# A change to a kernel

A Trainium2 kernel in raw Bass. Each change is traced through the code before it is run; then its result is given, and at the end why.

## The inputs

From the reference program:

~~~python
kernel_name = 'mk_sandwich_d1_jaxref_r4_f5bb2b'
~~~

The reference program's inputs, by name, type and shape:

~~~text
L0_attn_x: float32 [8, 512, 256]
L0_attn_Wqk_t: float32 [256, 256]
L0_attn_Wv_t: float32 [256, 256]
L0_attn_Wo_t: float32 [256, 256]
L0_attn_tau_t: float32 [16, 1, 1]
L0_attn_Wqk_c: float32 [256, 256]
L0_attn_Wv_c: float32 [256, 256]
L0_attn_Wo_c: float32 [256, 256]
L0_attn_tau_c: float32 [8, 1, 1]
L0_attn_ln1_w: float32 [256]
L0_attn_ln1_b: float32 [256]
L0_attn_ln2_w: float32 [256]
L0_attn_ln2_b: float32 [256]
L0_attn_gamma1: float32 [256]
L0_attn_gamma2: float32 [256]
L0_ffn_w_router: float32 [256, 8]
L0_ffn_w1: float32 [8, 256, 1024]
L0_ffn_b1: float32 [8, 1024]
L0_ffn_w2: float32 [8, 1024, 256]
L0_ffn_b2: float32 [8, 256]
~~~

## The kernel

This version passes the check below. Parts that the changes do not touch are left out, as marked.

~~~python
import math
import struct
from contextlib import ExitStack
import numpy as np
import concourse.bass as bass
from concourse import mybir
B, N, D = 8, 512, 256
H, DH = 16, 16
CH, CDH = 8, 32
NE, HID = 8, 1024
EPS = 1e-5
P = 128
C = N // P
KC = D // P
TOK = B * N
SUB = 256
HALVES = SUB // P
SUBTILES = (2 * TOK + NE * (SUB - 1)) // SUB
# ... lines 19 to 24 left out
ROW = D + 4
W1ROW = (D + 1) * HID // P
W2ROW = HID * D // P + D
GROUPS = H // 4
SETS = 2 * GROUPS
UNITS = 4 * SETS
KA = 102
PRE_USES, POST_USES, LATE_USES = 7, 18, 4
# ... lines 33 to 39 stand in the diff
                      ("iota8", 4 * NE), ("region", 4 * NE), ("token", B * C), ("steps", NE * STEPS_E),
                      ("before", VE * VE), ("regions", VE), ("expert_steps", VE), ("unit", SUBTILES),
# ... lines 42 to 46 left out
VEC = {}
_at = 0
for _name, _width in [("gamma1", D), ("gamma2", D), ("tau_t", H), ("tau_c", 2), ("ln1_w", KC), ("ln1_b", KC),
                      ("ln2_w", KC), ("ln2_b", KC), ("router", KC * NE)]:
# ... lines 51 to 61 stand in the diff
    do.update(own)
    def body(b, par, att=True, early=False, pre=False, post=False, late=False, first=False):
        for pos in range(2 * SETS):
            if att:
                do["att"](b, par, pos, first)
# ... lines 67 to 83 left out
    do["drain"](B - 1, 1)
    body(B, 0, att=False, post=True, late=True)
    body(B + 1, 1, att=False, late=True)
def at_least(eng, sem, value):
    if not isinstance(value, int) or value > 0:
        eng.wait_ge(sem, value)
def wait_alone(eng, sem, value, spare):
    eng.wait_ge(sem, value)
    eng.sem_inc(spare, 1)
class Chain:
    def __init__(self, eng, sem, per):
        self.eng, self.sem, self.per, self.n, self.b = eng, sem, per, 0, 0
# ... lines 96 to 98 left out
    def at(self, b):
        assert self.n in (0, self.per), (self.n, self.per)
        self.b, self.n = b, 0
    def wait(self, spare=None):
        self.eng.wait_ge(self.sem, self.b * self.per + self.n)
        if spare is not None:
            self.eng.sem_inc(spare, 1)
def program(nc, x, weights, vecs, consts, experts1, experts2, out):
    f32, bf16, i32, u32 = mybir.dt.float32, mybir.dt.bfloat16, mybir.dt.int32, mybir.dt.uint32
    ACT, ALU, AX = mybir.ActivationFunctionType, mybir.AluOpType, mybir.AxisListType
    ds = bass.ds
    IND = bass.IndirectOffsetOnAxis
    qs = nc.dram_tensor("q_parts", (KC, 3, DH, H // KC, N), bf16, kind="Internal").ap()
    ns = nc.dram_tensor("norm_parts", (3, H, N), bf16, kind="Internal").ap()
    rows = nc.dram_tensor("expert_rows", (NE * TOK, ROW), f32, kind="Internal").ap()
    ys = nc.dram_tensor("choice_rows", (2 * TOK + SUBTILES * SUB, D), f32, kind="Internal").ap()
    outer = ExitStack()
    with outer:
# ... lines 117 to 120 left out
        sb, _, sem = make(outer)
        alone = sem("alone")
        X = sb("X", [P, B * C, D], f32)
        KT = sb("KT", [P, NCONST], f32)
        COUNT = sb("COUNT", [P, C + 1, NE], f32)
# ... lines 126 to 143 left out
        def stats(v, chain, src, st, mv, var, signal):
            v.sem_inc(alone, 1)
            for c in range(C):
                chain.did(v.bn_stats(st[:, c, :], src(c)))
            chain.wait(alone)
            for c in range(C):
                chain.did(v.bn_aggr(mv[:, c, :], st[:, c, :]))
            chain.wait()
            v.tensor_scalar_add(var, mv[:, :, 1], EPS).then_inc(signal, 1)
        STATS = 2 * C
        mix = ExitStack()
        with mix:
# ... lines 156 to 163 left out
            SM = sb("SM", [P, 4, 2, C], f32)
            Z1 = sb("Z1", [P, C, D], f32)
            XT = sb("XT", [P, KC, N], f32)
            QF = sb("QF", [P, KC, N], f32)
            QR = sb("QR", [P, KC, N], f32)
            QP = sb("QP", [P, KC, 3, N], bf16)
# ... lines 170 to 172 left out
            OPA = sb("OPA", [KA, 2, 8 * N], bf16)
            OPB = sb("OPB", [KA, 2, 8 * N], bf16)
            VA = sb("VA", [P, 2, C, H, 32], f32)
            E = sb("E", [P, 2, 4, 2, N], f32)
            OT = sb("OT", [P, GROUPS, N], f32)
            ON = sb("ON", [P, C, D], f32)
            REC = sb("REC", [P, C, H], f32)
            OTN = sb("OTN", [P, KC, N], f32)
            ST2 = sb("ST2", [P, C, 6], f32)
# ... lines 182 to 188 stand in the diff
            LX = sb("LX", [P, 2, CDH], f32)
            LS = sb("LS", [P, 4, 2], f32)
            AT = sb("AT", [P, 2, P], f32)
# ... lines 192 to 194 left out
            ZERO = sb("ZERO", [P, C * ROW], f32)
# ... lines 196 to 202 left out
            PX = sb("PX", [P, 2, C, NE], f32)
# ... lines 204 to 208 left out
            PA = pb("PA", [P, N], f32)
# ... lines 210 to 214 left out
            setup_done, setup_pool, early_links = sem("setup_done"), sem("setup_pool"), sem("early_links")
            pre_links, post_links = sem("pre_links"), sem("post_links")
            z1_ready, rs_ready = sem("z1_ready"), sem("rs_ready")
            qf_ready, sq_ready, qp_ready, np_ready = sem("qf_ready"), sem("sq_ready"), sem("qp_ready"), sem("np_ready")
            pre_full, pre_free = sem("pre_full"), sem("pre_free")
            post_full = sem("post_full")
# ... lines 221 to 227 stand in the diff
                                                              sem("lx_ready"), sem("at_ready"))
            mb_ready, we_ready, z3_ready, z3t_ready = sem("mb_ready"), sem("we_ready"), sem("z3_ready"), sem("z3t_ready")
            lg_ready, pr_ready, oh_ready, slot_ready = sem("lg_ready"), sem("pr_ready"), sem("oh_ready"), sem("slot_ready")
            table_links = sem("table_links")
            rows_clear, x1_ready, x1_links = sem("rows_clear"), sem("x1_ready"), sem("x1_links")
            half_ready = sem("half_ready")
            sent, rows_free = sem("sent"), sem("rows_free")
            HALF = sb("HALF", [P, 2, C], f32)
            WARM = sb("WARM", [P, C], f32)
            var1_ready, root1_ready = sem("var1_ready"), sem("root1_ready")
# ... lines 238 to 257 stand in the diff
                return PA[:, :]
            block = mix.enter_context(nc.Block())
            @block.sync
            def _(sp):
                xv = x.rearrange("(b p c) e -> b p c e", p=P, c=C)
                sp.dma_start(X[:, 0:C, :], xv[0]).then_inc(x_loaded, 16)
                sp.dma_start(VV[:, :], vecs).then_inc(v_loaded, 16)
                sp.dma_start(KT[:, :], consts).then_inc(v_loaded, 16)
                sp.dma_start(W[:, :, :, :], weights.rearrange("p (w k n) -> p w k n", w=6, k=KC)).then_inc(w_loaded, 16)
                for b in range(1, B):
                    sp.dma_start(X[:, C * b:C * b + C, :], xv[b]).then_inc(x_rest, 16)
# ... lines 269 to 297 stand in the diff
                    store_norms(b)
                    load(b, 0)
                do["sq"] = sq
                schedule(sp, do)
            @block.gpsimd
            def _(pool):
                g = nc.gpsimd
                pool.sem_inc(rows_free, 1)
                two_ones = struct.unpack("<f", struct.pack("<I", 0x3F803F80))[0]
# ... lines 307 to 321 stand in the diff
                        pool.wait_ge(qf_ready, KC * b + m + 1)
                        g.tensor_tensor(SQ[:, m, :], QF[:, m, :], QF[:, m, :], ALU.mult).then_inc(sq_ready, 1)
                    return step
                do["qk0"], do["qk1"] = qk(0), qk(1)
                def residual(b, par):
# ... lines 327 to 329 left out
                    g.tensor_copy(mus, MU[:, ds(C * b, C)]).then_inc(x1_links, 1)
                    g.tensor_copy(rss, RS[:, ds(C * b, C)]).then_inc(x1_links, 1)
# ... lines 332 to 338 left out
                def prefix(b, par):
                    pool.wait_ge(rows_clear, 16 * (b + 1))
                    wait_alone(pool, slot_ready, b + 1, alone)
                    for c in range(C):
                        for k in range(2):
                            g.indirect_dma_start(out=rows, out_offset=IND(ap=SLOT[:, k, c:c + 1], axis=0),
                                                 in_=PAY[:, c, :], in_offset=None).then_inc(sent, 16)
                    pool.wait_ge(sent, 16 * 2 * C * (b + 1))
                    pool.sem_inc(rows_free, 1)
# ... lines 348 to 354 stand in the diff
                        rest_of_setup()
                do["norm1"] = norm1
                def root(b, n):
                    pool.wait_ge(var2_ready, 3 * b + n + 1)
                    g.tensor_tensor(SM2[:, 3, :], SM2[:, 0, :], HALF[:, 0, :], ALU.pow).then_inc(root2_ready, 1)
                def proj(b, par):
                    root(b, 0)
# ... lines 362 to 369 stand in the diff
                a = nc.scalar
# ... lines 371 to 374 left out
                def take(b, j):
                    act.wait_ge(pre_full, PRE_USES * b + j + 1)
# ... lines 377 to 381 left out
                def xt(k):
                    def step(b, par):
                        take(b, k)
                        affine(XT[:, k, :], bank(b, k), vec("ln1_w")[:, k:k + 1], vec("ln1_b")[:, k:k + 1]).then_inc(pre_free, 1)
                    return step
                do["xt0"], do["xt1"] = xt(0), xt(1)
                def qk(m):
                    def step(b, par):
                        take(b, 2 + m)
# ... lines 391 to 397 stand in the diff
                do["qk0"], do["qk1"] = qk(0), qk(1)
                def vv(i):
                    def step(b, par):
                        take(b, 5 + i)
                        at_least(act, pv_done, SETS * (b - 1))
                        if isinstance(b, int) and b == 0:
                            act.wait_ge(setup_pool, 6)
                        a.copy(VA[:, par, 2 * i:2 * i + 2, :, 0:DH],
                               PA[:, :].rearrange("p (c h d) -> p c h d", c=2, h=H)).then_inc(pre_free, 1)
                    return step
                do["v0"], do["v1"] = vv(0), vv(1)
                def sq(b, par):
# ... lines 410 to 417 stand in the diff
                        a.copy(OTN[:, m, :], takep(b, 4 + m)).then_inc(post_free[m], 1)
                do["ontok"] = ontok
                def x2t(b, par):
                    for k in range(KC):
                        affine(X2T[:, k, :], takep(b, 8 + k), vec("ln2_w")[:, k:k + 1], vec("ln2_b")[:, k:k + 1]
                               ).then_inc(post_free[k], 1)
                do["x2t"] = x2t
                def qkc(b, par):
# ... lines 426 to 428 left out
                do["qkc"] = qkc
                def mixc(b, par):
                    a.copy(MB[:, :, :], takep(b, 14).rearrange("p (k e) -> p k e", k=2)).then_inc(post_free[0], 1)
                do["mix"] = mixc
                def weff(b, par):
# ... lines 434 to 445 stand in the diff
                    if first and pos == 0:
                        act.wait_ge(setup_done, 1)
                    if pos % 2 == 0:
                        at_least(act, pv_done, SETS * b + s - 1)
# ... lines 450 to 456 left out
                def evacuate(b, g):
                    act.wait_ge(pv_done, SETS * b + 2 * g + 2)
                    if g == 0:
                        at_least(act, post_full, POST_USES * (b - 1) + C)
                    a.copy(OT[:, g, :], PO[:, :]).then_inc(po_read, 1)
# ... lines 462 to 468 left out
                do["drain"] = lambda b, par: evacuate(b, GROUPS - 1)
                def soft_c(b, par):
                    act.wait_ge(l_ready, b + 1)
                    for k in range(2):
                        a.activation(LX[:, k, :], L[:, k, :], ACT.Exp, bias=LS[:, 1, k:k + 1],
# ... lines 474 to 480 stand in the diff
            @block.vector
            def _(dve):
# ... lines 483 to 489 stand in the diff
                    v.tensor_scalar_mul(vec("tau_t"), vec("tau_t"), 2.0 / math.sqrt(DH))
                    v.tensor_scalar_mul(vec("tau_c"), vec("tau_c"), 2.0 / math.sqrt(N))
# ... lines 492 to 496 left out
                    dve.wait_ge(setup_pool, 6)
                early = Chain(dve, early_links, 2 * C + 2)
                pre = Chain(dve, pre_links, 2 * KC + 3)
                post = Chain(dve, post_links, 3 * STATS + 2 * C + 10)
                late = Chain(dve, late_links, 3 * C + 15)
                def take(b, j):
                    dve.wait_ge(pre_full, PRE_USES * b + j + 1)
# ... lines 504 to 506 left out
                def xs(b, c, n=1):
                    return X[:, ds(C * b + c, n), :]
                do = {}
                def norm1(b, par):
                    early.at(b)
                    if isinstance(b, int) and b == 0:
# ... lines 513 to 519 stand in the diff
                    early.wait(alone)
                    for c in range(C):
                        early.did(v.bn_aggr(MV[:, c, :], ST[:, c, :]))
                    early.wait()
                    early.did(v.tensor_scalar_add(var[:, 0, :], MV[:, :, 1], EPS))
# ... lines 525 to 530 stand in the diff
                        i = v.tensor_scalar(Z1[:, c:c + 1, :], xs(b, c), MV[:, c, 0:1], r[:, 1, c:c + 1],
                                            ALU.subtract, ALU.mult)
                    i.then_inc(z1_ready, 1)
# ... lines 534 to 540 stand in the diff
                            pre.at(b)
                        dve.wait_ge(pre_free, PRE_USES * b + 3 + m)
                        pre.did(v.tensor_tensor(QR[:, m, :], QF[:, m, :], QP[:, m, 0, :], ALU.subtract))
                        pre.wait()
                        pre.did(v.tensor_copy(QP[:, m, 1, :], QR[:, m, :]))
# ... lines 546 to 552 stand in the diff
                    dve.wait_ge(pre_free, PRE_USES * b + 5)
                    pre.did(v.tensor_copy(NP[:, 0, :], NF[:, 0, :]))
# ... lines 555 to 561 left out
                def untok(half):
                    def step(b, par):
                        if half == 0:
                            post.at(b)
                        for c in (2 * half, 2 * half + 1):
                            ps = takep(b, c).rearrange("p (h e) -> p h e", e=32)
                            post.did(v.reciprocal(REC[:, c, :], ps[:, :, DH]))
                            post.wait()
                            v.tensor_tensor(ON[:, c, :].rearrange("p (h e) -> p h e", e=DH), ps[:, :, 0:DH],
# ... lines 571 to 581 stand in the diff
                    for i in range(2):
                        v.tensor_tensor(X1[:, 2 * i:2 * i + 2, :], takep(b, 6 + i).rearrange("p (c e) -> p c e", c=2),
# ... lines 584 to 594 stand in the diff
                    v.tensor_tensor(DG[:, :, :], GS[:, :, :], const("ident").unsqueeze(1).to_broadcast([P, 2, P]),
                                    ALU.mult).then_inc(dg_ready, 1)
                do["gram"] = gram
                def dist(b, par):
                    ps = takep(b, 13)[:, 0:2 * P].rearrange("p (k e) -> p k e", k=2)
# ... lines 600 to 606 left out
                    post.wait()
                    for k in range(2):
                        post.did(v.tensor_scalar_mul(L[:, k, :], L[:, k, :], vec("tau_c")[:, k:k + 1]))
                    post.wait()
                    post.did(v.reduce_max(LS[:, 0, :], L[:, :, :], AX.X))
                    post.wait()
                    v.tensor_scalar_mul(LS[:, 1, :], LS[:, 0, :], -1.0).then_inc(l_ready, 1)
                do["dist"] = dist
                def mixc(b, par):
                    dve.wait_ge(lx_ready, 2 * b + 2)
                    post.did(v.reciprocal(LS[:, 3, :], LS[:, 2, :]))
                    post.wait()
                    for k in range(2):
                        post.did(v.tensor_scalar_mul(LX[:, k, :], LX[:, k, :], LS[:, 3, k:k + 1]))
                    post.wait()
# ... lines 622 to 626 left out
                def chan(b, par):
                    for i in range(2):
                        v.tensor_tensor(X1[:, 2 * i:2 * i + 2, :], takep(b, 16 + i).rearrange("p (c e) -> p c e", c=2),
# ... lines 630 to 653 stand in the diff
                    dve.wait_ge(late_free, LATE_USES * b + 3)
# ... lines 655 to 661 stand in the diff
                    late.did(v.reciprocal(R4[:, 2, :], R4[:, 1, :]))
                    late.wait()
                    late.did(v.tensor_tensor(PR[:, :, :], PR[:, :, :], bc(R4[:, 2, :]), ALU.mult))
                    late.wait(alone)
                    for c in range(C):
                        late.did(v.max(TOP[:, c, :], PR[:, c, :]))
                    late.wait(alone)
                    for c in range(C):
                        late.did(v.max_index(TI[:, c, :], TOP[:, c, :], PR[:, c, :]))
                    late.wait()
                    late.did(v.tensor_copy(TF[:, :, 0:2], TI[:, :, 0:2]))
                    late.wait()
                    iota = const("iota8").rearrange("p (c e) -> p c e", e=NE)
                    for k in range(2):
                        late.did(v.tensor_tensor(OH[:, k, :, :], iota, bc(TF[:, :, k]), ALU.is_equal))
                    late.did(v.tensor_copy(PAY[:, :, D:D + 2], TOP[:, :, 0:2]))
# ... lines 678 to 687 stand in the diff
                        late.did(v.tensor_tensor(COUNT[:, c + 1, :], COUNT[:, c, :], PX[:, 1, c, :], ALU.add))
                        late.wait()
                    late.did(v.tensor_tensor(RK[:, 0, :, :], COUNT[:, 0:C, :], PX[:, 0, :, :], ALU.add))
                    late.wait()
                    late.did(v.tensor_copy(COUNT[:, 0, :], COUNT[:, C, :]))
# ... lines 693 to 706 left out
            def _(pe):
# ... lines 708 to 710 left out
                def give(b, j):
                    if isinstance(b, int) and b == 0 and j < 4:
# ... lines 713 to 729 stand in the diff
                do = {}
                def pv(b, par, s, jc):
                    g, jp = s // 2, s % 2
                    if jc == 0:
                        pe.wait_ge(e_ready, UNITS * b + 4 * s + 4)
                        if s == 0:
                            pe.wait_ge(pre_free, PRE_USES * (b + 1))
# ... lines 737 to 741 left out
                    if jc == 1:
                        i.then_inc(pv_done, 1)
# ... lines 744 to 751 stand in the diff
                        at_least(pe, e_ready, UNITS * b + u - 1)
                        hh = (4 * (s // 2) + h) % 8
                        for jc in range(2):
                            key = hh * N + (2 * (s % 2) + jc) * P
                            ins = t.matmul(PS[:, u % 2, jc, :], OPA[0:KA, m, key:key + P], OPB[0:KA, m, hh * N:hh * N + N],
# ... lines 757 to 769 left out
                def xt(k):
                    def step(b, par):
                        pe.wait_ge(z1_ready, b + 1)
                        ps = give(b, k)
# ... lines 774 to 778 left out
                def qk(m):
                    def step(b, par):
                        ps = give(b, 2 + m)
                        if isinstance(b, int) and b == 0:
                            pe.wait_ge(w_loaded, 16)
                        for k in range(KC):
                            i = t.matmul(ps[:, :], W[:, wqk, k, m * P:m * P + P], XT[:, k, :], start=(k == 0), stop=(k == KC - 1))
                        i.then_inc(pre_full, 1)
                    return step
                do["qk0"], do["qk1"] = qk(0), qk(1)
                def sq(b, par):
                    ps = give(b, 4)
                    for m in range(KC):
                        pe.wait_ge(sq_ready, KC * b + m + 1)
# ... lines 793 to 795 left out
                def vv(i):
                    def step(b, par):
                        ps = give(b, 5 + i)
# ... lines 799 to 806 left out
                def untok(half):
                    def step(b, par):
                        pe.wait_ge(po_read, GROUPS * (b + 1))
                        for c in (2 * half, 2 * half + 1):
                            ps = givep(b, c)
# ... lines 812 to 816 left out
                def ontok(b, par):
                    emptied(pe, b, 2)
                    emptied(pe, b, 3)
                    for m in range(KC):
                        ps = givep(b, 4 + m)
# ... lines 822 to 825 left out
                def rows_times(b, j, lhs, rhs):
                    for i in range(2):
                        ps = givep(b, j + i)
# ... lines 829 to 834 left out
                def proj(b, par):
# ... lines 836 to 841 left out
                def x2t(b, par):
                    pe.wait_ge(z2_ready, b + 1)
                    for k in range(KC):
                        ps = givep(b, 8 + k)
# ... lines 846 to 849 left out
                def qkc(b, par):
# ... lines 851 to 854 left out
                def gram(b, par):
                    emptied(pe, b, 10)
                    emptied(pe, b, 11)
                    ps = givep(b, 12)
# ... lines 859 to 864 left out
                def dist(b, par):
                    pe.wait_ge(dg_ready, b + 1)
                    ps = givep(b, 13)
# ... lines 868 to 872 left out
                def mixc(b, par):
                    pe.wait_ge(at_ready, b + 1)
                    ps = givep(b, 14)
# ... lines 876 to 879 left out
                def weff(b, par):
                    emptied(pe, b, 14)
                    ps = givep(b, 15)
# ... lines 883 to 888 left out
                def chan(b, par):
# ... lines 890 to 892 left out
                def z3t(b, par):
                    pe.wait_ge(z3_ready, b + 1)
                    for k in range(KC):
                        ps = give_late(b, k)
# ... lines 897 to 900 left out
                def logits(b, par):
                    pe.wait_ge(late_free, LATE_USES * b + KC)
                    ps = give_late(b, 2)
# ... lines 904 to 909 left out
                def prefix(b, par):
                    pe.wait_ge(oh_ready, b + 1)
                    ps = give_late(b, 3)
                    sel = OH[:, 2, :, :].rearrange("p c e -> p (c e)")
                    t.matmul(ps[:, 0:C * NE], const("lower"), sel, start=True, stop=True)
                    t.matmul(ps[:, C * NE:2 * C * NE], const("ones"), sel, start=True, stop=True).then_inc(late_full, 1)
# ... lines 916 to 929 left out
def fill_tables(nc, dve, table_links, COUNT, const, free, tables):
    v, ALU, AX = nc.vector, mybir.AluOpType, mybir.AxisListType
    RI, WI, OK, DUMP, FE = tables
    S, at = SUBTILES, [0]
# ... lines 934 to 989 left out
    first, limit, expert, row = chosen[:, 0, :], chosen[:, 1, :], chosen[:, 2, :], take(S, HALVES)
# ... lines 991 to 1005 left out
def stage2(nc, make, tables, const, alone, rows, ys, experts1, experts2):
# ... lines 1007 to 1015 left out
    WIDE = 2 * SUB
# ... lines 1017 to 1019 left out
    with ctx:
        sb, pb, sem = make(ctx)
# ... lines 1022 to 1061 left out
        def _(sp):
            for t in range(NUNITS):
                row = nc.sync.value_load(WI[0:1, t:t + 1], min_val=0, max_val=(NE - 1) * P)
                if t >= 2:
                    sp.wait_ge(b1_ready, t - 1)
                    sp.wait_ge(w1_lo, PIECES * (t - 1))
                sp.dma_start(WG1[:, t % 2, :], experts1[bass.ds(row, P), :]).then_inc(w1_loaded[t % 2], 16)
                if t >= 2:
                    sp.wait_ge(b2_ready, t - 1)
                    sp.wait_ge(w2_lo, PIECES * (t - 1))
                sp.dma_start(WG2[:, t % 2, :], experts2[bass.ds(row, P), :]).then_inc(w2_loaded[t % 2], 16)
        @block.gpsimd
        def _(pool):
# ... lines 1075 to 1089 left out
            def weigh_bias(t):
# ... lines 1091 to 1093 left out
                g.tensor_tensor(BW[:, 0:n, :], WG2[:, t % 2, HC * D:].unsqueeze(1).to_broadcast([P, n, D]),
                                G[:, t % 2, 0:n].unsqueeze(2).to_broadcast([P, n, D]), ALU.mult).then_inc(b2_ready, 1)
# ... lines 1096 to 1107 left out
        def _(act):
            a = nc.scalar
            def prepare(t):
# ... lines 1111 to 1113 left out
                a.copy(XP[:, 0, :, 0:width(t)], PT[:, :, 0:width(t)]).then_inc(x_hi, 1)
                act.wait_ge(w1_loaded[t % 2], 16 * (t // 2 + 1))
                a.copy(B1[:, :], WG1[:, t % 2, KC * HID:]).then_inc(b1_ready, 1)
                for q in PIECE_ORDER:
                    a.copy(piece(W1P[:, 0, :], q), piece(WG1[:, t % 2, :], q)).then_inc(w1_hi, 1)
                act.wait_ge(w2_loaded[t % 2], 16 * (t // 2 + 1))
                for q in range(PIECES):
                    if t >= 1:
                        act.wait_ge(y_region, chunk_free(t - 1, 2 * q + 1))
                    a.copy(piece(W2P[:, 0, :], q), piece(WG2[:, t % 2, :], q)).then_inc(w2_hi, 1)
            def hidden(t):
                n = chunks_per_group(t)
                act.wait_ge(b1_ready, t + 1)
                for j in range(groups_of(t)):
# ... lines 1128 to 1136 left out
                    a.copy(region(0, j), PH[:, u % BANKS, :]).then_inc(h_hi, 1)
# ... lines 1138 to 1202 left out
        def _(pe):
            m = nc.tensor
            terms = ((0, 0), (0, 1), (1, 0))
            def first(t):
                n, w = chunks_per_group(t), width(t)
                pe.wait_ge(x_lo, t + 1)
                for j in range(groups_of(t)):
# ... lines 1210 to 1216 left out
                    for c in range(n * j, n * j + n):
                        at = c % n * w
# ... lines 1219 to 1232 left out
            def second(t):
# ... lines 1234 to 1236 left out
                for c in range(HC):
# ... lines 1238 to 1242 left out
                    for i in range(blocks_of(t)):
                        for a, o in terms:
                            at = j * WIDE + c % n * w + i * P
# ... lines 1246 to 1256 left out
def stage3(nc, make, X, rsqrt, ys, out):
# ... lines 1258 to 1260 left out
    CC = 2 * C
    ctx = ExitStack()
    with ctx:
        sb, pb, sem = make(ctx)
        YC = sb("YC", [P, 2, 2, 2, C * D], f32)
        S = sb("S", [P, 2, CC, D], f32)
# ... lines 1267 to 1270 left out
        SM = sb("SMF", [P, 3, CC], f32)
        R = sb("RF3", [P, 2, 2, CC], f32)
# ... lines 1273 to 1280 left out
        def _(sp):
            for i in range(STEPS3):
                at_least(sp, summed, 2 * (i - 1))
                for h in range(2):
                    sp.dma_start(YC[:, i % 2, h, :, :], yv[2 * i + h]).then_inc(loaded[i % 2][h], 16)
# ... lines 1286 to 1294 left out
        def _(dve):
# ... lines 1296 to 1298 left out
            def add(i):
                at_least(dve, stored[i % 2], 32 * (i // 2))
                for h in range(2):
                    dve.wait_ge(normed, CC * i + C * h + C)
                    b = 2 * i + h
                    v.tensor_tensor(O[:, i % 2, C * h:C * h + C, :], T[:, i % 2, C * h:C * h + C, :],
                                    X[:, C * b:C * b + C, :], ALU.add).then_inc(added, 1)
# ... lines 1306 to 1346 left out
        at, w = CONST[name]
# ... lines 1348 to 1385 left out
        at, w = VEC[name]
# ... lines 1387 to 1403 left out
~~~

## The check

Each version is built for the chip and then run in the instruction-level simulator with its race detector on. The run must end, and the outputs must be finite and agree with the reference within bounds. A version can fail by a data race, a semaphore race, a deadlock, NaN or inf, wrong values, a read of memory that it has not written, or a refusal by the build. The simulator fills memory that was never written with NaN and refuses most reads of bytes that still belong to an earlier tile.

## Change 1, to the kernel above

~~~diff
--- before.py
+++ after.py
@@ -33,7 +33,7 @@
 BEHIND = 3
 BANK = POST_USES // 2
 LOADS = 16 * 11
-STORES = 16 * (H + 1)
+STORES = 16 * (3 * KC + 1)
 CONST = {}
 _at = 0
 for _name, _width in [("ident", P), ("lower", P), ("ones", P), ("neg_half", P), ("indicator", 2 * H),
@@ -51,11 +51,11 @@
     VEC[_name] = (_at, _width)
     _at += _width
 NVEC = _at
-EARLY_AT = {9: ['norm1']}
-PRE_AT = {0: ['xt0'], 1: ['xt1'], 2: ['qk0'], 3: ['qk1'], 7: ['sq'], 14: ['v0'], 15: ['v1']}
-POST_AT = {2: ['residual'], 3: ['untok0'], 4: ['untok1', 'ontok'], 5: ['proj'], 8: ['x2t'], 9: ['qkc'], 10: ['gram', 'clear'],
+EARLY_AT = {8: ['norm1'], 9: ['z1']}
+PRE_AT = {0: ['xt0'], 1: ['xt1'], 2: ['qk0'], 3: ['qk1', 'split0'], 4: ['split1'], 7: ['sq'], 14: ['v0'], 15: ['v1']}
+POST_AT = {2: ['residual', 'untok0'], 3: ['untok1'], 4: ['ontok'], 5: ['proj'], 6: ['z2'], 8: ['x2t'], 9: ['qkc'], 10: ['gram'],
            11: ['dist'], 12: ['soft_c'], 13: ['mix'], 14: ['weff'], 15: ['chan']}
-LATE_AT = {8: ['z3t'], 9: ['logits'], 10: ['soft'], 13: ['prefix']}
+LATE_AT = {0: ['chan_add'], 1: ['chan_norm'], 4: ['z3t'], 5: ['logits'], 6: ['soft'], 8: ['top'], 11: ['prefix'], 12: ['begin']}
 STEPS = [name for at in (EARLY_AT, PRE_AT, POST_AT, LATE_AT) for names in at.values() for name in names]
 def schedule(eng, own):
     do = dict.fromkeys(STEPS + ["att", "att_end", "drain"], lambda *_: None)
@@ -182,7 +182,8 @@
             MV2 = sb("MV2", [P, C, 2], f32)
             SM2 = sb("SM2", [P, 6, C], f32)
             X1 = sb("X1", [P, C, D], f32)
-            Z2, X2T, QC, Z3T = ON, OTN, ON, QF
+            Z3T = sb("Z3T", [P, KC, N], f32)
+            Z2, X2T, QC = ON, OTN, ON
             GS = sb("GS", [P, 2, P], f32)
             DG = sb("DG", [P, 2, P], f32)
             L = sb("L", [P, 2, CDH], f32)
@@ -221,7 +222,7 @@
             late_full, late_free, late_links = sem("late_full"), sem("late_free"), sem("late_links")
             post_free = [sem("post_free0"), sem("post_free1")]
             q_written = sem("q_written")
-            op_loaded = [sem("op_loaded0"), sem("op_loaded1")]
+            op_loaded = [sem(f"op_loaded{g}") for g in range(GROUPS)]
             s_full, e_ready, pv_done, po_read = sem("s_full"), sem("e_ready"), sem("pv_done"), sem("po_read")
             on_ready, otn_ready, z2_ready, x2t_ready = sem("on_ready"), sem("otn_ready"), sem("z2_ready"), sem("x2t_ready")
             qc_ready, dg_ready, l_ready, lx_ready, at_ready = (sem("qc_ready"), sem("dg_ready"), sem("l_ready"),
@@ -238,20 +239,27 @@
             var2_ready, root2_ready = sem("var2_ready"), sem("root2_ready")
             def emptied(eng, b, j):
                 eng.wait_ge(post_free[j % 2], BANK * b + j // 2 + 2)
-            def operand(tile, m):
-                return tile[:, m, :].rearrange("p (h n) -> p h n", h=H // KC)
-            def load_keys(eng, m):
-                a, v = operand(OPA, m), qs[m].rearrange("k d h n -> (k d) h n")
+            def operand(tile, g):
+                first = g % 2 * 4
+                return tile[:, g // 2, :].rearrange("p (h n) -> p h n", h=H // KC)[:, first:first + 4]
+            def load_keys(eng, g):
+                a, first = operand(OPA, g), g % 2 * 4
+                v = qs[g // 2].rearrange("k d h n -> (k d) h n")[:, first:first + 4]
                 for at, parts in ((0, 3), (3, 2), (5, 1)):
-                    eng.dma_start(a[DH * at:DH * (at + parts)], v[0:DH * parts]).then_inc(op_loaded[m], 16)
-                eng.dma_start(a[6 * DH:6 * DH + 3], ns[:, 8 * m:8 * m + 8, :]).then_inc(op_loaded[m], 16)
-            def load_queries(eng, m):
-                o = operand(OPB, m)
+                    eng.dma_start(a[DH * at:DH * (at + parts)], v[0:DH * parts]).then_inc(op_loaded[g], 16)
+                eng.dma_start(a[6 * DH:6 * DH + 3], ns[:, 4 * g:4 * g + 4, :]).then_inc(op_loaded[g], 16)
+            def load_queries(eng, g):
+                o, first = operand(OPB, g), g % 2 * 4
                 for at, part in ((5, 2), (4, 1), (3, 1), (2, 0), (1, 0), (0, 0)):
-                    eng.dma_start(o[DH * at:DH * at + DH], qs[m][part]).then_inc(op_loaded[m], 16)
-                eng.dma_start(o[6 * DH + 3:6 * DH + 6], ns[:, 8 * m:8 * m + 8, :]).then_inc(op_loaded[m], 16)
-            def late_over(b):
-                return LATE_USES * (b + 1)
+                    eng.dma_start(o[DH * at:DH * at + DH], qs[g // 2][part][:, first:first + 4]).then_inc(op_loaded[g], 16)
+                eng.dma_start(o[6 * DH + 3:6 * DH + 6], ns[:, 4 * g:4 * g + 4, :]).then_inc(op_loaded[g], 16)
+            def late_bank():
+                return PA[:, :]
+            def others_emptied(pe, b, j):
+                if isinstance(b, int) and b + BEHIND >= B:
+                    pe.wait_ge(pre_free, PRE_USES * B)
+                else:
+                    pe.wait_ge(pre_free, PRE_USES * (b + BEHIND) + (4 if j == 0 else 5))
             def bank(b, j):
                 if isinstance(b, int) and b == 0 and j in (1, 2):
                     return PB[:, j - 1, :]
@@ -269,29 +277,30 @@
                 sp.wait_ge(setup_pool, 6)
                 def store(b, m):
                     wait_alone(sp, qp_ready, KC * b + m + 1, alone)
-                    at_least(sp, op_loaded[m], LOADS * b)
-                    for h in range(H // KC):
-                        sp.dma_start(qs[m][:, :, h, :].rearrange("x d n -> d x n"), QP[DH * h:DH * h + DH, m, :, :]
-                                     ).then_inc(q_written, 16)
+                    for g in (2 * m, 2 * m + 1):
+                        at_least(sp, op_loaded[g], LOADS * b)
+                    for k in range(3):
+                        sp.dma_start(qs[m][k].rearrange("d h n -> h d n"), QP[:, m, k, :]).then_inc(q_written, 16)
                 def store_norms(b):
                     at_least(sp, np_ready, b + 1)
                     sp.dma_start(ns.rearrange("x h n -> h x n"), NP[:, :, :]).then_inc(q_written, 16)
                 def load(b, m):
                     wait_alone(sp, q_written, STORES * (b + 1), alone)
                     at_least(sp, s_full, UNITS * b - UNITS // 2 * (1 - m))
-                    load_keys(sp, m)
-                    if not (isinstance(b, int) and b == 0):
-                        load_queries(sp, m)
+                    for g in (2 * m, 2 * m + 1):
+                        load_keys(sp, g)
+                        if not (isinstance(b, int) and b == 0 and g == 0):
+                            load_queries(sp, g)
+                def clear(b):
+                    sp.dma_start(rows.rearrange("(e b p r) f -> b p e (r f)", e=NE, b=B, p=P)[ds(b, 1)]
+                                 .rearrange("a p e f -> (a p) e f"),
+                                 ZERO[:, :].unsqueeze(1).to_broadcast([P, NE, C * ROW])).then_inc(rows_clear, 16)
                 def att(b, par, pos, first):
                     if pos == 0:
                         load(b, 1)
+                    if pos == 9:
+                        clear(b)
                 do = {"att": att}
-                def clear(b, par):
-                    at_least(sp, rows_free, b + 1)
-                    sp.dma_start(rows.rearrange("(e b p r) f -> b p e (r f)", e=NE, b=B, p=P)[ds(b, 1)]
-                                 .rearrange("a p e f -> (a p) e f"),
-                                 ZERO[:, :].unsqueeze(1).to_broadcast([P, NE, C * ROW])).then_inc(rows_clear, 16)
-                do["clear"] = clear
                 def sq(b, par):
                     store(b, 0)
                     store(b, 1)
@@ -307,15 +316,16 @@
                 g.memset(HALF[:, :, :], -0.5).then_inc(half_ready, 1)
                 pool.wait_ge(half_ready, 1)
                 g.memset(OPA[6 * DH:KA, :, :].bitcast(f32), two_ones).then_inc(setup_pool, 1)
+                pool.wait_ge(setup_pool, 1)
+                g.memset(AT[:, :, :], 0.0).then_inc(setup_pool, 1)
+                g.memset(ZERO[:, :], 0.0).then_inc(setup_pool, 1)
+                g.memset(COUNT[:, :, :], 0.0).then_inc(setup_pool, 1)
                 def rest_of_setup():
                     pool.wait_ge(z1_ready, 1)
-                    pool.wait_ge(setup_pool, 1)
+                    pool.wait_ge(setup_pool, 4)
                     g.memset(OPB[6 * DH:KA, :, :].bitcast(f32), two_ones).then_inc(setup_pool, 1)
-                    pool.wait_ge(setup_pool, 2)
+                    pool.wait_ge(setup_pool, 5)
                     g.memset(VA[:, :, :, :, :], 1.0).then_inc(setup_pool, 1)
-                    g.memset(AT[:, :, :], 0.0).then_inc(setup_pool, 1)
-                    g.memset(ZERO[:, :], 0.0).then_inc(setup_pool, 1)
-                    g.memset(COUNT[:, :, :], 0.0).then_inc(setup_pool, 1)
                 do = {}
                 def qk(m):
                     def step(b, par):
@@ -348,7 +358,7 @@
                 do["prefix"] = prefix
                 def norm1(b, par):
                     if isinstance(b, int) and b == 0:
-                        pool.wait_ge(setup_pool, 1)
+                        pool.wait_ge(setup_pool, 4)
                     pool.wait_ge(var1_ready, b + 1)
                     g.tensor_tensor(SM[:, 3, :, :], SM[:, 0, :, :], HALF[:, 0:2, :], ALU.pow).then_inc(root1_ready, 1)
                     if isinstance(b, int) and b == 0:
@@ -362,8 +372,10 @@
                 do["proj"] = proj
                 def chan(b, par):
                     root(b, 1)
+                do["chan"] = chan
+                def chan_add(b, par):
                     root(b, 2)
-                do["chan"] = chan
+                do["chan_add"] = chan_add
                 schedule(pool, do)
             @block.scalar
             def _(act):
@@ -391,7 +403,6 @@
                         at_least(act, sq_ready, KC * b)
                         at_least(act, qp_ready, KC * b)
                         at_least(act, q_written, STORES * b)
-                        at_least(act, lg_ready, b - BEHIND + 1)
                         a.copy(QF[:, m, :], bank(b, 2 + m)).then_inc(qf_ready, 1)
                         a.copy(QP[:, m, 0, :], bank(b, 2 + m)).then_inc(pre_free, 1)
                     return step
@@ -410,8 +421,7 @@
                     if isinstance(b, int) and b == 0:
                         act.wait_ge(q_written, STORES)
                         act.wait_ge(setup_pool, 6)
-                        for m in range(KC):
-                            load_queries(act, m)
+                        load_queries(act, 0)
                 do["sq"] = sq
                 def ontok(b, par):
                     for m in range(KC):
@@ -434,12 +444,9 @@
                     a.copy(WE[:, :, :], takep(b, 15).rearrange("p (k e) -> p k e", k=2)).then_inc(post_free[1], 1)
                 do["weff"] = weff
                 def z3t(b, par):
-                    if not isinstance(b, int) or b + BEHIND < B:
-                        act.wait_ge(sq_ready, KC * (b + BEHIND + 1))
-                        act.wait_ge(qp_ready, KC * (b + BEHIND + 1))
                     for k in range(KC):
                         act.wait_ge(late_full, LATE_USES * b + k + 1)
-                        a.copy(Z3T[:, k, :], PA[:, :]).then_inc(late_free, 1)
+                        a.copy(Z3T[:, k, :], late_bank()).then_inc(late_free, 1)
                 do["z3t"] = z3t
                 def att(b, par, pos, first):
                     s = pos // 2
@@ -474,7 +481,7 @@
                                      accum_out=LS[:, 2, k:k + 1]).then_inc(lx_ready, 1)
                 do["soft_c"] = soft_c
                 def soft(b, par):
-                    act.wait_ge(lg_ready, b + 2)
+                    act.wait_ge(lg_ready, b + 1)
                     a.activation(PR[:, :, :], LG[:, :, :], ACT.Exp).then_inc(pr_ready, 1)
                 do["soft"] = soft
                 schedule(act, do)
@@ -483,7 +490,6 @@
                 v = nc.vector
                 for bank in range(2):
                     dve.sem_inc(post_free[bank], 1)
-                dve.sem_inc(lg_ready, 1)
                 def scales():
                     dve.wait_ge(v_loaded, 32)
                     dve.wait_ge(w_loaded, 16)
@@ -513,7 +519,7 @@
                         dve.wait_ge(x_loaded, 16)
                     if isinstance(b, int) and b == 1:
                         dve.wait_ge(x_rest, 16 * (B - 1))
-                    var, r = SM[:, 0, :, :], SM[:, 3, :, :]
+                    var = SM[:, 0, :, :]
                     dve.sem_inc(alone, 1)
                     for c in range(C):
                         early.did(v.bn_stats(ST[:, c, :], X[:, ds(C * b + c, 1), :].rearrange("p a e -> p (a e)")))
@@ -525,6 +531,9 @@
                     v.tensor_scalar(var[:, 1, :], MV[:, :, 1], 1.0 + EPS, EPS * EPS, ALU.mult, ALU.add).then_inc(var1_ready, 1)
                     early.did(v.tensor_copy(MU[:, ds(C * b, C)], MV[:, :, 0]))
                     early.wait()
+                do["norm1"] = norm1
+                def z1(b, par):
+                    r = SM[:, 3, :, :]
                     dve.wait_ge(root1_ready, b + 1)
                     at_least(dve, pre_full, PRE_USES * (b - 1) + 2)
                     for c in range(C):
@@ -534,7 +543,7 @@
                     v.tensor_copy(RS[:, ds(C * b, C)], r[:, 0, :]).then_inc(rs_ready, 1)
                     if isinstance(b, int) and b == 0:
                         scales()
-                do["norm1"] = norm1
+                do["z1"] = z1
                 def qk(m):
                     def step(b, par):
                         if m == 0:
@@ -546,7 +555,7 @@
                         pre.wait()
                         v.tensor_tensor(QP[:, m, 2, :], QR[:, m, :], QP[:, m, 1, :], ALU.subtract).then_inc(qp_ready, 1)
                     return step
-                do["qk0"], do["qk1"] = qk(0), qk(1)
+                do["split0"], do["split1"] = qk(0), qk(1)
                 def sq(b, par):
                     take(b, 4)
                     v.tensor_copy(NF[:, 0, :], PA[0:H, :]).then_inc(pre_free, 1)
@@ -571,11 +580,11 @@
                                             REC[:, c, :].unsqueeze(2).to_broadcast([P, H, DH]), ALU.mult).then_inc(post_free[c % 2], 1)
                     return step
                 do["untok0"], do["untok1"] = untok(0), untok(1)
-                def stats2(b, n, src):
-                    var, r = SM2[:, 0, :], SM2[:, 3, :]
-                    stats(v, post, src, ST2, MV2, var, var2_ready)
+                def stats2(b, src):
+                    stats(v, post, src, ST2, MV2, SM2[:, 0, :], var2_ready)
+                def root2(b, n):
                     dve.wait_ge(root2_ready, 3 * b + n + 1)
-                    return MV2, r
+                    return MV2, SM2[:, 3, :]
                 def proj(b, par):
                     dve.wait_ge(x1_ready, 2 * (b + 1))
                     dve.sem_inc(alone, 1)
@@ -584,11 +593,14 @@
                                         X1[:, 2 * i:2 * i + 2, :], ALU.add).then_inc(post_free[i], 1)
                     emptied(dve, b, 6)
                     emptied(dve, b, 7)
-                    mv, r = stats2(b, 0, lambda c: X1[:, c, :])
+                    stats2(b, lambda c: X1[:, c, :])
+                do["proj"] = proj
+                def z2(b, par):
+                    mv, r = root2(b, 0)
                     for c in range(C):
                         i = v.tensor_scalar(Z2[:, c, :], X1[:, c, :], mv[:, c, 0:1], r[:, c:c + 1], ALU.subtract, ALU.mult)
                     i.then_inc(z2_ready, 1)
-                do["proj"] = proj
+                do["z2"] = z2
                 def gram(b, par):
                     v.tensor_copy(GS[:, :, :], takep(b, 12)[:, 0:2 * P].rearrange("p (k e) -> p k e", k=2)).then_inc(post_free[0], 1)
                     emptied(dve, b, 12)
@@ -630,24 +642,31 @@
                                         X1[:, 2 * i:2 * i + 2, :], ALU.add).then_inc(post_free[i], 1)
                     emptied(dve, b, 16)
                     emptied(dve, b, 17)
-                    mv, r = stats2(b, 1, lambda c: X1[:, c, :])
+                    stats2(b, lambda c: X1[:, c, :])
+                do["chan"] = chan
+                def chan_add(b, par):
+                    post.b = b
+                    mv, r = root2(b, 1)
                     for c in range(C):
                         post.did(v.tensor_scalar(X1[:, c, :], X1[:, c, :], mv[:, c, 0:1], r[:, c:c + 1], ALU.subtract, ALU.mult))
                     post.wait()
                     post.did(v.tensor_tensor(xs(b, 0, C), xs(b, 0, C), X1[:, :, :], ALU.add))
                     post.wait()
-                    mv, r = stats2(b, 2, lambda c: X[:, ds(C * b + c, 1), :].rearrange("p a e -> p (a e)"))
+                    stats2(b, lambda c: X[:, ds(C * b + c, 1), :].rearrange("p a e -> p (a e)"))
+                do["chan_add"] = chan_add
+                def chan_norm(b, par):
+                    mv, r = root2(b, 2)
                     dve.wait_ge(rows_free, b + 1)
                     for c in range(C):
                         i = v.tensor_scalar(PAY[:, c:c + 1, 0:D], xs(b, c), mv[:, c, 0:1], r[:, c:c + 1], ALU.subtract, ALU.mult)
                     i.then_inc(z3_ready, 1)
-                do["chan"] = chan
+                do["chan_norm"] = chan_norm
                 def bc(ap):
                     return ap.unsqueeze(2).to_broadcast([P, C, NE])
                 def logits(b, par):
                     late.at(b)
                     dve.wait_ge(late_full, LATE_USES * b + 3)
-                    ps = PA[:, 0:C * NE].rearrange("p (c e) -> p c e", e=NE)
+                    ps = late_bank()[:, 0:C * NE].rearrange("p (c e) -> p c e", e=NE)
                     late.did(v.reduce_max(R4[:, 0, :], ps, AX.X))
                     late.wait()
                     v.tensor_tensor(LG[:, :, :], ps, bc(R4[:, 0, :]), ALU.subtract).then_inc(late_free, 1)
@@ -655,7 +674,7 @@
                     v.tensor_copy(PAY[:, :, D + 3], const("token").rearrange("p (b c) -> p b c", c=C)[:, ds(b, 1), :]
                                   .rearrange("p a c -> p (a c)")).then_inc(lg_ready, 1)
                 do["logits"] = logits
-                def soft(b, par):
+                def top(b, par):
                     dve.wait_ge(pr_ready, b + 1)
                     late.did(v.reduce_sum(R4[:, 1, :], PR[:, :, :], AX.X))
                     late.wait()
@@ -678,10 +697,10 @@
                     late.did(v.tensor_copy(PAY[:, :, D + 2], TF[:, :, 0]))
                     late.wait()
                     v.tensor_tensor(OH[:, 2, :, :], OH[:, 0, :, :], OH[:, 1, :, :], ALU.add).then_inc(oh_ready, 1)
-                do["soft"] = soft
+                do["top"] = top
                 def prefix(b, par):
                     dve.wait_ge(late_full, LATE_USES * b + 4)
-                    v.tensor_copy(PX[:, :, :, :], PA[:, 0:2 * C * NE].rearrange("p (k c e) -> p k c e", k=2, c=C)
+                    v.tensor_copy(PX[:, :, :, :], late_bank()[:, 0:2 * C * NE].rearrange("p (k c e) -> p k c e", k=2, c=C)
                                   ).then_inc(late_free, 1)
                     dve.wait_ge(late_free, LATE_USES * b + 4)
                     for c in range(C):
@@ -713,17 +732,16 @@
                         at_least(pe, pre_free, KC if j >= KC else 0)
                     else:
                         at_least(pe, pre_free, PRE_USES * b + j)
+                    if j == 4:
+                        at_least(pe, late_free, LATE_USES * (b - BEHIND) + 3)
                     if j == 5:
-                        at_least(pe, late_free, late_over(b - BEHIND))
+                        at_least(pe, late_free, LATE_USES * (b - BEHIND) + 4)
                     return bank(b, j)
                 def give_late(b, j):
-                    if j == 0:
-                        if isinstance(b, int) and b + BEHIND >= B:
-                            pe.wait_ge(pre_free, PRE_USES * B)
-                        else:
-                            pe.wait_ge(pre_free, PRE_USES * (b + BEHIND) + 5)
+                    if j in (0, 3):
+                        others_emptied(pe, b, j)
                     at_least(pe, late_free, LATE_USES * b + j)
-                    return PA
+                    return late_bank()
                 def givep(b, j):
                     pe.wait_ge(post_free[j % 2], BANK * b + j // 2 + 1)
                     return PB[:, j % 2, :]
@@ -744,8 +762,8 @@
                 def att(b, par, pos, first):
                     s = pos // 2
                     m = s // (SETS // 2)
-                    if pos % SETS == 0:
-                        pe.wait_ge(op_loaded[m], LOADS * (b + 1))
+                    if pos % GROUPS == 0:
+                        pe.wait_ge(op_loaded[pos // GROUPS], LOADS * (b + 1))
                     for i in range(2):
                         h = 2 * (pos % 2) + i
                         u = 4 * s + h
~~~

### Trace

1. Hunks in order.
 - `STORES` goes from 16*17 to 16*(3*KC+1) = 112.
 - The step tables move. `norm1`/`z1` and `qk*`/`split*` are separated, `chan` becomes `chan`, `chan_add`, `chan_norm`, and `clear` leaves `POST_AT`. Late steps move earlier, and `begin` is a new name.
 - `Z3T` gets its own SBUF, 4 KiB per partition, instead of `QF`.
 - `op_loaded` becomes four semaphores. `operand`, `load_keys` and `load_queries` work per group of 4 heads.
 - `late_bank` is `PA`. `others_emptied` replaces one wait.
 - SP: three stores per m, loads per g, and `clear(b)` at attention position 9 without `rows_free`.
 - Pool: memsets are reordered, and root(b, 2) moves to `chan_add`.
 - ACT: `lg_ready`, `sq_ready` and `qp_ready` waits are dropped, and `soft` waits b+1.
 - DVE: the `lg_ready` seed is dropped, norms are split from stats, and steps are renamed.
 - PE: `give`, `give_late` and the `op_loaded` wait change.

2. `STORES`. `store(b,0)` and `store(b,1)` issue three DMAs each and `store_norms` one: 7*16 = 112 per b. `load` waits 112*(b+1), the whole sum issued so far, so no partial count can meet it. Closed.

3. Store shapes. The source `QP[:, m, k, :]` is [128,512], and the destination `qs[m][k].rearrange("d h n -> h d n")` is [8,16,512]. Element order agrees: partition 16h+d maps to (h,d). The counts are both 65,536. The SBUF side steps partitions in dim 0 only. Whether the builder takes unequal ranks is not shown by any printed line, and the Trainium skill does not say. This stays a small uncertainty.

4. `op_loaded`. Per g, `load_keys` gives 3+1 and `load_queries` 6+1, so 11*16 = `LOADS`. At b=0, g=0 takes its queries from ACT's `load_queries(act, 0)`, and g=1,2,3 take theirs from SP. PE waits at pos 0,4,8,12 for `op_loaded[pos // GROUPS]`. Heads for pos 0-3 are s=0,1, which is group 0, and pos 12-15 are s=6,7, which is group 3. `hh` for s=2 starts at 4, matching `first = 4`. Closed.

5. Setup counts. OPA gives 1, and AT, ZERO, COUNT after a wait for 1 give 4. OPB after a wait for 4 gives 5, and VA after a wait for 5 gives 6. `norm1` on the pool waits 4. SP and ACT still wait 6, a total that includes all of them. `rest_of_setup` waits `z1_ready` 1, which DVE's `z1(0)` raises after the pool's root. No cycle appears.

6. `PA` sharing. `pre_free` per b goes xt0 1, xt1 2, qk0 3, qk1 4, sq 5, v 6 and 7. Late(b) runs beside pre(b+3), by `body(B, 0, ... late=True)` and BEHIND = 3. `give_late(b,0)` waits 7(b+3)+4 (qk1 emptied), sq's `give` waits `late_free` 4(b-3)+3 (logits emptied), `give_late(b,3)` waits +5 (sq emptied), and v0's `give` waits +4. For late(0) and pre(3) that is 25, 3, 26, 4. Positions are 3, 4-5, 7, 11, 14, in the same order. At the tail b+3 >= 8 the wait is 56, the total. Closed.

7. `Z3T`. Does ACT overwrite it while PE still reads for logits(b-1)? `a.copy(Z3T...)` waits `late_full` 4b+1. PE's z3t(b) waits `late_free` 4b, and that needs DVE's prefix read, which follows logits(b-1). Closed. `QF` then needs only the kept `sq_ready` and `qp_ready` waits.

8. `lg_ready`. The seed is gone and `soft` waits b+1. logits(b) raises it to b+1. Of the printed waits none still counts the seed.

9. Split norms. `chan(b)` ends with `var2_ready` 3b+2. In the next body at pos 0, pool root(b,2) waits 3b+3, and DVE `chan_add` waits `root2_ready` 3b+2, supplied by root(b,1) at pos 15. `post.b = b` keeps the chain's index, and `post.at(b+1)` comes at pos 2, after the chain's 42 are counted. `MV2`, `X1` and `SM2` are not rewritten between pos 15 and pos 1, unless `residual` does so at pos 2. Its wait is left out, but the step stands after `chan_norm`. `z2` at 6 follows `proj` at 5. `begin` has no printed definition, so it defaults to the empty lambda.

10. untok0 at pos 2. PE waits `po_read` 4(b+1), which depends on ACT's evacuation of group 3. Its exact position is in left-out lines. The later group needs that PO bank too, so it looks due by then. Nothing printed contradicts it.

11. `clear`. Formerly it waited `rows_free` >= b+1. The pool raises that after prefix(b-1), and prefix(b-1) had itself waited `rows_clear` >= 16b. So clear(b-1) was fully landed before clear(b) was issued. Now `if pos == 9: clear(b)` issues with no wait on `rows_clear` or `rows_free`.
 First trips: body 0 issues clear(0), body 1 clear(1), body 2 at pos 9 clear(2). The first waiter is the pool's prefix(0), in body 2 at pos 11: `pool.wait_ge(rows_clear, 16 * (b + 1))`, that is 16. Up to 48 increments from three DMAs can feed it.

12. Does something else order clear(0) before clear(1)? Between them SP waits on `qp_ready`, `op_loaded`, `np_ready`, `q_written` and `s_full`. None of those descends from a clear's completion. They share SP's queue, but the Trainium skill's DMA page says that completion is not FIFO per issuing engine. It also says that two DMAs in flight on one semaphore can satisfy a wait before the first has landed. So if both were in flight together, a count of 16 might be part of clear(0) plus part of clear(1). A middle trip is the same: prefix(3) waits 64 while clear(4) and clear(5) are already out. Only the last, prefix(7), waits for the total 128.

13. Is the data itself disjoint? clear(b) zeroes rows 512b to 512b+511 of every expert, and scatter(b') writes ranks below 512(b'+1). For b' < b these do not overlap, so dropping `rows_free` is harmless in bytes. If indirect writes are judged on the whole `rows` AP, clear(2) against prefix(0)'s scatter is also unordered. But scatter(0) against clear(0) rests on that wait itself, so a semaphore fault there would precede it.

14. Weighing. Groups, counts, PA handover and the norm split hold in the printed lines. The likely fault is `rows_clear`: several clears raise it beside a wait for an intermediate multiple, on every schedule from prefix(0). A race detector should report that wait before any scatter conflict. A data race on `rows` ranks second, and the unequal-rank store is a lesser doubt. The forecast is a semaphore race.

Verdict before the run: it fails with a semaphore race (chance of passing: 17 in 100).

### Result

The version passed the check.

## Why change 1 passed

A near version failed with a data race:

~~~text
RaceCondition: Single-core race (core 0)
READ(X1) without proper synchronization with prior op WRITE(X1) which is DVE instruction #411, but this READ is only synchronized with DVE instructions through #410.
Prior Instruction I-2238 : DVE TensorScalarPtr wait:S[root2_ready]>=R[DVE_tmp_2235] out=[dt.float32@X1_set:[[1024, 128], [1, 256]]] in=[dt.float32@X1_set:[[1024, 128], [1, 256]], dt.float32@MV2_set:[[8, 128], [1, 1]], dt.float32@SM2_set+12:[[24, 128], [1, 1]]] op0=AluOpType.subtract reverse0=False op1=AluOpType.mult reverse1=False apply_transpose=False is_tensor_scalar_addr=False is_scalar_tensor_tensor=False is_tensor_tensor_scan=False negate_second_output=False  update:S[post_links]++1
[cut]
~~~

From that version to this one:

~~~diff
--- before.py
+++ after.py
@@ -646,4 +646,5 @@
                 do["chan"] = chan
                 def chan_add(b, par):
+                    post.b = b
                     mv, r = root2(b, 1)
                     for c in range(C):
~~~

The place most easily broken is the split of `chan`. `chan_add(b)` continues the `post` chain one body later, at position 0, before `untok0` calls `post.at` at position 2. `Chain.wait` computes `self.b * self.per + self.n` from a Python field fixed while the program is written out. Where `b` is a runtime value (the code tests `isinstance(b, int)`), the field still holds the expression from the body written previously. On a later trip that is not this trip's batch. `post.b = b` sets the right one and leaves `n` running on, so `post.at` still finds 0 or 42.

Without that line the near version raced. Its message shows DVE #411, the subtract and multiply writing X1 behind a register-valued `root2_ready` wait, with a READ of X1 synchronised only through #410. The unnamed reader is likely `v.tensor_tensor(xs(b, 0, C), xs(b, 0, C), X1[:, :, :], ALU.add)`, whose `post.wait()` asked for too little. #410 is likely the variance write that `root2_ready` covers. In the kernel before the change this code ran inside `chan`, after `post.at(b)` of the same body.

The deciding rule comes from `Chain`, confirmed by the message. The Trainium skill's VectorE page agrees that a same-engine read-after-write needs a semaphore.

The trace in hindsight. Step 14 turned the shared `rows_clear` count of steps 11 and 12 into a forecast checker failure, said to arise "on every schedule". The DMA page supports only a possible hazard on silicon, and no printed line says that the checker reports an intermediate wait of this kind. The run shows that it accepted this one. The passing version still has the pattern: `pool.wait_ge(rows_clear, 16 * (b + 1))` with later clears possibly in flight. Its effect on a chip is not run.

Step 12 is also false in saying that no SP wait descends from a clear. In body 3, `store` waits for `qp_ready`. DVE raises that after `chan_norm(1)` has waited for `rows_free` 2, which the pool raises after prefix(0) has waited for `rows_clear` 16. So clear(3) cannot feed prefix(0)'s wait.

Step 9 did quote `post.b = b`, but said only that it "keeps the chain's index". It did not ask what `self.b` would hold across a runtime loop's trips, which `Chain.wait` and the `isinstance(b, int)` tests would have shown. Its claim that `MV2`, `X1` and `SM2` are not rewritten between position 15 and position 1 is also false as written: `chan_add` at position 0 rewrites `X1` in place, and its `stats2` rewrites `MV2` and `SM2[:, 0, :]`.

To carry over. When part of a step moves into the next loop body, check every Python-side counter it uses for an expression left from the body written before. Keep a skill page's hazard on silicon apart from a forecast of what the checker reports.
